# A change to a kernel

A Trainium2 kernel in Tile for eight cores. Each change is traced through the code before it is run; then its result is given, and at the end why.

## The inputs

From the reference program:

~~~python
kernel_name = 'mk_vit_tower_d1_tok_img1024_r4_d50052'
~~~

The reference program's inputs, by name, type and shape, before any split over the cores:

~~~text
x: bfloat16 [16, 256, 256, 1]
L0_tok_Wa: bfloat16 [1024, 1]
L0_tok_ba: bfloat16 [1]
L0_tok_Wd1: bfloat16 [3072, 3]
L0_tok_bd1: bfloat16 [3]
L0_tok_Wd2: bfloat16 [12288, 3]
L0_tok_bd2: bfloat16 [3]
L0_tok_Wd3: bfloat16 [49152, 3]
L0_tok_bd3: bfloat16 [3]
L0_attn_Wq: bfloat16 [256, 256]
L0_attn_bq: bfloat16 [256]
L0_attn_Wk: bfloat16 [256, 256]
L0_attn_bk: bfloat16 [256]
L0_attn_Wv: bfloat16 [256, 256]
L0_attn_bv: bfloat16 [256]
L0_ffn_w1: bfloat16 [1024, 256]
L0_ffn_b1: bfloat16 [1024]
L0_ffn_w2: bfloat16 [256, 1024]
L0_ffn_b2: bfloat16 [256]
~~~

## The kernel

This version passes the check below.

~~~python
import math
import numpy as np
import ml_dtypes
import concourse.tile as tile
import concourse.bass as bass
from concourse import mybir
from concourse.libnrt import PhysicalAddress
from concourse.replica_groups import logical_to_physical_core_id, get_dma_mask_from_physical
BF = mybir.dt.bfloat16
F16 = mybir.dt.float16
F32 = mybir.dt.float32
U16 = mybir.dt.uint16
I32 = mybir.dt.int32
DLIM = 1e20
ALU = mybir.AluOpType
ACTF = mybir.ActivationFunctionType
AX = mybir.AxisListType
EPS = 1e-5
def input_shard_spec():
    return {"x": (("core_a", "core_b", "hbm"), None, None, None)}
def _tables():
    cols = {}
    parts = []
    off = 0
    def add(name, a):
        nonlocal off
        full = np.zeros((128, a.shape[1]), np.float32)
        full[: a.shape[0]] = a
        cols[name] = (off, a.shape[1])
        parts.append(full)
        off += a.shape[1]
    p = np.arange(128)
    add("ident", np.eye(128))
    m2 = np.zeros((128, 128))
    m2[p, p // 2] = 1
    m2[p, 64 + p // 2] = np.where(p % 2 == 0, 1, -1)
    add("m2", m2)
    m3 = np.zeros((128, 128))
    m3[p, p // 4] = 1
    m3[p, 32 + p // 4] = np.where(p % 4 < 2, 1, -1)
    add("m3", m3)
    add("g2", (p[:, None] % 64 == np.arange(64)[None]).astype(np.float32))
    add("g3", ((p[:, None] % 32 == np.arange(32)[None]) & (p[:, None] < 64)).astype(np.float32))
    add("r1", np.full((128, 1), 0.5))
    add("r2", np.stack([0.25 * (p // 64 == i) for i in range(2)], 1))
    add("r3c", np.stack([0.125 * (p // 32 == i) for i in range(2)], 1))
    split = off
    add("i4", np.eye(128) / 4)
    add("ni4", -np.eye(128) / 4)
    add("s2", m2.T / 16)
    add("ns2", -m2.T / 16)
    add("r3", m3.T / 64)
    add("nr3", -m3.T / 64)
    bk = np.zeros((128, 2, 16))
    for ot in range(2):
        bk[p, ot, 8 * ot + p // 16] = 1
    add("bk", bk.reshape(128, 32))
    bfa = np.concatenate(parts, 1).astype(ml_dtypes.bfloat16)
    sel = np.zeros((128, 4, 7))
    sel[64:, 0, 0] = 1
    sel[:64, 1, 1] = 1
    sel[64:, 1, 2] = 1
    sel[:32, 2, 6] = 1
    sel[32:64, 2, 3] = 1
    sel[:32, 3, 4] = 1
    sel[32:64, 3, 5] = 1
    lnp = np.full((128, 2), -1e30)
    for pp in range(128):
        for s in range(2):
            t = 2 * pp + s
            n = t if t < 64 else (63 - (t - 192) if t >= 192 else 0)
            if n > 0:
                lnp[pp, s] = math.log(n)
    par = np.stack([(p % 32 < 16), (p % 32 >= 16)], 1).astype(np.float32)
    f = np.concatenate([sel.reshape(128, 28), lnp, par, np.minimum(lnp, 0)], 1).astype(np.float32)
    fo = {"sel": (0, 28), "lnp": (28, 2), "par": (30, 2), "lnp0": (32, 2)}
    wm = np.where(np.abs(p[:, None] // 32 - np.arange(256)[None] // 64) <= 1, 0.0, -1e30).astype(ml_dtypes.bfloat16)
    return bfa, cols, split, f, fo, wm
class Sched:
    LAT = 0.13
    def __init__(self, slots):
        self.ops = []
        self.w = {}
        self.r = {}
        self.slots = slots
        self.avail = {}
    def have(self, key, t):
        self.avail[key] = t
    def op(self, engs, fn, r=(), w=(), ps=(), bonus=0.0, name=""):
        k = len(self.ops)
        deps = set()
        t0 = 0.0
        for x in r:
            if x in self.w:
                deps.update(self.w[x])
            elif x in self.avail:
                t0 = max(t0, self.avail[x])
            else:
                raise KeyError(x)
            self.r.setdefault(x, set()).add(k)
        for x in w:
            deps.update(self.r.get(x, ()))
            deps.update(self.w.get(x, ()))
            self.w[x] = {k}
            self.r[x] = set()
        deps.discard(k)
        self.ops.append(dict(engs=engs, fn=fn, deps=deps, t0=t0, ps=ps, bonus=bonus, name=name))
        return k
    def run(self, free, dummy, dummy_cost, dummy_until):
        ops = self.ops
        n = len(ops)
        succ = [[] for _ in ops]
        for k, o in enumerate(ops):
            for d in o["deps"]:
                succ[d].append(k)
        pr = [0.0] * n
        for k in range(n - 1, -1, -1):
            c = min(ops[k]["engs"].values())
            pr[k] = c + max([pr[j] + self.LAT for j in succ[k]], default=0.0)
        prio = [pr[k] + ops[k]["bonus"] for k in range(n)]
        fin = [None] * n
        eng_of = [None] * n
        left = {}
        for k, o in enumerate(ops):
            for p in o["ps"]:
                left[p] = left.get(p, 0) + 1
        slot_free = {s: 0.0 for s in self.slots}
        order = []
        todo = set(range(n))
        def ready(k, e):
            o = ops[k]
            t = o["t0"]
            for d in o["deps"]:
                if fin[d] is None:
                    return None
                t = max(t, fin[d] + (0.0 if e == "T" and eng_of[d] == "T" else self.LAT))
            for p in o["ps"]:
                if p.slot is None:
                    c = [slot_free[s] for s in p.allowed if slot_free[s] is not None]
                    if not c:
                        return None
                    t = max(t, min(c))
            return t
        while todo:
            cand = []
            for k in todo:
                for e, c in ops[k]["engs"].items():
                    t = ready(k, e)
                    if t is not None:
                        cand.append((max(t, free[e]), e, k, c))
            if not cand:
                raise RuntimeError("stuck: " + str([ops[k]["name"] for k in sorted(todo)][:20]))
            best = {}
            for st, e, k, c in cand:
                if k not in best or st + c < best[k]:
                    best[k] = st + c
            cand = [x for x in cand if x[0] + x[3] <= best[x[2]] + 0.05]
            tmin = min(x[0] for x in cand)
            now = [x for x in cand if x[0] <= tmin + 1e-9]
            now.sort(key=lambda x: (-prio[x[2]], x[0] + x[3]))
            st, e, k, c = now[0]
            alt = [x for x in cand if x[1] == e and prio[x[2]] > prio[k] + 0.3 and x[0] < st + 0.4 * c]
            if alt:
                alt.sort(key=lambda x: (x[0], -prio[x[2]]))
                st, e, k, c = alt[0]
            if e == "T" and st < dummy_until:
                while free["T"] + dummy_cost <= st - 0.02:
                    order.append(("dummy", "T"))
                    free["T"] += dummy_cost
            for p in ops[k]["ps"]:
                if p.slot is None:
                    c_ = [(slot_free[s], s) for s in p.allowed if slot_free[s] is not None]
                    p.slot = min(c_)[1]
                    slot_free[p.slot] = None
            fin[k] = st + c
            eng_of[k] = e
            free[e] = st + c
            for p in ops[k]["ps"]:
                left[p] -= 1
                p.last = max(p.last, fin[k])
                if left[p] == 0:
                    slot_free[p.slot] = p.last + self.LAT
            todo.discard(k)
            order.append((k, e))
        for k, e in order:
            if k == "dummy":
                dummy()
            else:
                ops[k]["fn"](e)
        return max(f for f in fin)
class Direct:
    def op(self, engs, fn, r=(), w=(), ps=(), bonus=0.0, name=""):
        for p in ps:
            if p.slot is None:
                p.slot = p.allowed[0]
        fn(next(iter(engs)))
class PS:
    def __init__(self, allowed):
        self.allowed = allowed
        self.slot = None
        self.last = 0.0
        self.tile = None
def kernel(tc, ins, outs):
    nc = tc.nc
    out = outs[0]
    x = ins["x"]
    g = lambda k: ins["L0_" + k]
    POOL, SP, ACT = mybir.EngineType.Pool, mybir.EngineType.SP, mybir.EngineType.Activation
    V, S, P, T = nc.vector, nc.scalar, nc.gpsimd, nc.tensor
    bfa, cols, split, ff, fo, wm = _tables()
    wm_d = nc.inline_tensor(wm)
    tab_d = nc.inline_tensor(bfa)
    tabf_d = nc.inline_tensor(ff)
    with tc.sbuf_pool(name="c", bufs=1) as cp, tc.psum_pool(name="pp", bufs=1) as pp, \
            tc.manual_schedule(engines={mybir.EngineType.PE, ACT, mybir.EngineType.DVE, POOL}):
        ct = lambda shape, dt, name: cp.tile(shape, dt, name=name)
        ct2 = lambda shape, dt, name: [cp.tile(shape, dt, name=f"{name}{k}") for k in range(2)]
        SLOTS = {"sp0": 2, "sp1": 2, "pv0": 1, "sm0": 1, "sm1": 1}
        sch = Sched(list(SLOTS))
        op = sch.op
        def psv(p, shape, dt=F32):
            if p.tile is None:
                nb = SLOTS[p.slot]
                p.tile = pp.tile([128, 512 * nb], F32, tag=p.slot, name=p.slot)
            v = p.tile[:]
            n = 1
            for s_ in shape[1:]:
                n *= s_
            if dt != F32:
                v = v.bitcast(dt)
            v = v[0:shape[0], 0:n]
            if len(shape) > 2:
                names = "abcd"[: len(shape) - 1]
                kw = {names[i]: shape[1 + i] for i in range(len(names))}
                v = v.rearrange("p (" + " ".join(names) + ") -> p " + " ".join(names), **kw)
            return v
        def copy(e, o, i):
            if e == "S":
                S.copy(out=o, in_=i)
            elif e == "V":
                V.tensor_copy(out=o, in_=i)
            else:
                P.tensor_copy(out=o, in_=i)
        def scopy(e, o, i, k):
            if e == "S":
                S.activation(o, i, ACTF.Copy, scale=k)
            else:
                (V if e == "V" else P).tensor_scalar(out=o, in0=i, scalar1=k, scalar2=None, op0=ALU.mult)
        EN = {"V": V, "P": P}
        TOK = ("sm0", "sm1", "pv0")
        BIG = ("sp0", "sp1")
        SM = ("sm0", "sm1")
        xt = ct([128, 2, 2, 256], BF, "xt")
        tab = ct([128, bfa.shape[1]], BF, "tab")
        tabf = ct([128, ff.shape[1]], F32, "tabf")
        wd3 = ct([128, 3, 384], BF, "wd3")
        wd2 = ct([128, 2, 192], BF, "wd2")
        wd1 = ct([128, 2, 96], BF, "wd1")
        wa = ct([128, 32], BF, "wa")
        biasb = ct([128, 2, 12], BF, "biasb")
        wqkv = ct([128, 3, 2, 256], BF, "wqkv")
        w1s = ct([128, 8, 256], BF, "w1s")
        w2s = ct([128, 2, 1024], BF, "w2s")
        bkr = ct([2, 128], BF, "bkr")
        bpad = ct([128, 1536], BF, "bpad")
        b2r = ct([128, 256], BF, "b2r")
        b2b = ct([128, 256], F16, "b2b")
        epsb = ct([128, 1], F32, "epsb")
        warm = ct([128, 512], BF, "warm")
        c256 = ct([128, 128], BF, "c256")
        c025 = ct([128, 256], BF, "c025")
        onesb = ct([128, 128], BF, "onesb")
        ones1 = ct([128, 128], F32, "ones1")
        t3 = ct([128, 2, 128], BF, "t3")
        nc.sync.dma_start(out=xt[:, 0], in_=x[0].rearrange("(p s) c o -> p s (c o)", p=128))
        nc.scalar.dma_start(out=xt[:, 1], in_=x[1].rearrange("(p s) c o -> p s (c o)", p=128))
        nc.sync.dma_start(out=wd3[:], in_=g("tok_Wd3").rearrange("(t p c) k -> p t (c k)", t=3, p=128))
        nc.scalar.dma_start(out=tab[:, 0:split], in_=tab_d[:, 0:split])
        S.preload_act_table_set("natural_log_exp_and_others")
        V.memset(warm[:], 0.0)
        V.memset(t3[:], 0.0)
        P.memset(wd2[0:64, 0, :], 0.0)
        P.memset(wd1[0:32, 0, :], 0.0)
        P.memset(wd1[64:128], 0.0)
        P.memset(wa[32:64], 0.0)
        P.memset(wa[64:128], 0.0)
        P.memset(biasb[:], 0.0)
        P.memset(biasb[0:1, :, 11:12], -1e30)
        nc.sync.dma_start(out=wd2[64:128, 0, :], in_=g("tok_Wd2")[0:4096].rearrange("(p c) k -> p (c k)", p=64))
        nc.sync.dma_start(out=wd2[:, 1, :], in_=g("tok_Wd2")[4096:].rearrange("(p c) k -> p (c k)", p=128))
        nc.scalar.dma_start(out=wd1[32:64, 0, :], in_=g("tok_Wd1")[0:1024].rearrange("(p c) k -> p (c k)", p=32))
        nc.scalar.dma_start(out=wd1[0:64, 1, :], in_=g("tok_Wd1")[1024:].rearrange("(p c) k -> p (c k)", p=64))
        nc.scalar.dma_start(out=wa[0:32], in_=g("tok_Wa").rearrange("(p c) k -> p (c k)", p=32))
        for k, sl in (("bd3", (0, 3)), ("bd2", (3, 6)), ("bd1", (6, 9)), ("ba", (9, 10))):
            nc.gpsimd.dma_start(out=biasb[0:1, :, sl[0]:sl[1]], in_=g("tok_" + k)[None, None, :].broadcast_to([1, 2, sl[1] - sl[0]]))
        nc.gpsimd.dma_start(out=tabf[:], in_=tabf_d[:])
        P.memset(ones1[:], 1.0)
        P.memset(epsb[:], EPS)
        P.memset(bpad[:].bitcast(F32), 0.0)
        for i, k in enumerate("qkv"):
            nc.sync.dma_start(out=wqkv[:, i], in_=g("attn_W" + k).rearrange("(t p) e -> p t e", p=128))
        nc.sync.dma_start(out=tab[:, split:], in_=tab_d[:, split:])
        nc.sync.dma_start(out=w2s[:], in_=g("ffn_w2").rearrange("(t p) e -> p t e", p=128))
        nc.sync.dma_start(out=w1s[:], in_=g("ffn_w1").rearrange("(t p) e -> p t e", p=128))
        nc.sync.dma_start(out=bkr[:], in_=g("attn_bk").rearrange("(t p) -> t p", p=128))
        nc.sync.dma_start(out=bpad[0:1, 0:256], in_=g("attn_bq")[None, :])
        nc.sync.dma_start(out=bpad[0:1, 256:512], in_=g("attn_bv")[None, :])
        nc.sync.dma_start(out=bpad[0:1, 512:1536], in_=g("ffn_b1")[None, :])
        nc.sync.dma_start(out=b2r[:], in_=g("ffn_b2")[None, :].broadcast_to([128, 256]))
        P.memset(c025[:], 0.25)
        P.memset(onesb[:], 1.0)
        P.memset(c256[:], 256.0)
        for k, t in dict(x0=2.4, x1=2.9, wd3=3.9, tab=4.2, wd2=4.7, wd1=5.5, wa=6.5, biasb=5.2, tabf=5.5, wq=5.2, wk=6.1, wv=6.5, tab2=7.4,
                         w2s=9.0, w1s=10.6, bkr=11.0, bpad=11.6, b2r=12.0).items():
            sch.have(k, t)
        c = lambda n: tab[:, cols[n][0]:cols[n][0] + cols[n][1]]
        cf = lambda n: tabf[:, fo[n][0]:fo[n][0] + fo[n][1]]
        ident = c("ident")
        dm = pp.tile([128, 512], F32, tag="dm", name="dm")
        def dummy():
            T.matmul(dm[:], warm[:, 0:128], warm[:], start=True, stop=True)
        for k in range(9):
            dummy()
        rr = ct([128, 2, 2, 256], BF, "rr")
        c1 = ct([128, 2, 4, 128], BF, "c1")
        t2 = ct([128, 2, 2, 64], BF, "t2")
        c2 = ct([128, 2, 2, 64], BF, "c2")
        c3 = ct([128, 2, 128], BF, "c3")
        t3v = t3[:, :, 0:64].rearrange("p t (i c) -> p t i c", i=2)
        a1 = c1[:, :, 0]
        AS = (ALU.add, ALU.subtract)
        def tt(e, o, a, b, f):
            EN[e].tensor_tensor(out=o, in0=a, in1=b, op=f)
        B0 = 40.0
        for i in range(2):
            for k in range(2):
                op({"V": 0.2}, lambda e, i=i, k=k: tt(e, rr[:, i, k], xt[:, i, 0], xt[:, i, 1], AS[k]), r=[f"x{i}"], w=[f"rr{i}{k}"], bonus=B0)
            op({"V": 0.335}, lambda e, i=i: tt(e, c1[:, i, 0:2], rr[:, i, :, 0::2], rr[:, i, :, 1::2], ALU.add),
               r=[f"rr{i}0", f"rr{i}1"], w=[f"c1a{i}"], bonus=B0 + 1)
            op({"V": 0.335}, lambda e, i=i: tt(e, c1[:, i, 2:4], rr[:, i, :, 0::2], rr[:, i, :, 1::2], ALU.subtract),
               r=[f"rr{i}0", f"rr{i}1"], w=[f"c1b{i}"], bonus=B0)
        for k in range(2):
            op({"V": 0.2}, lambda e, k=k: tt(e, t2[:, k], a1[:, :, 0::2], a1[:, :, 1::2], AS[k]), r=["c1a0", "c1a1"], w=[f"t2{k}"], bonus=B0 + 1)
        for k in range(2):
            op({"V": 0.135}, lambda e, k=k: tt(e, t3v[:, k], t2[:, 0, :, 0::2], t2[:, 0, :, 1::2], AS[k]), r=["t20"], w=[f"t3{k}"], bonus=B0 + 1)
        p23 = PS(TOK)
        p2 = lambda: psv(p23, [128, 512])[:, 0:256]
        p3 = lambda: psv(p23, [128, 512])[:, 256:512]
        op({"T": 0.22}, lambda e: (T.matmul(p2(), c("m2"), t2[:], start=True, stop=True),
                                   T.matmul(p3(), c("m3"), t3[:], start=True, stop=True)),
           r=["t20", "t21", "t30", "t31", "tab"], w=["p23"], ps=[p23], bonus=B0)
        op({"S": 0.27, "V": 0.33}, lambda e: copy(e, c2[:].rearrange("p t i c -> p (t i c)"), p2()), r=["p23"], w=["c2"], ps=[p23], bonus=B0)
        op({"S": 0.27, "V": 0.33}, lambda e: copy(e, c3[:].rearrange("p t c -> p (t c)"), p3()), r=["p23"], w=["c3"], ps=[p23], bonus=B0)
        wT = ct([128, 3, 2, 256], BF, "wT")
        w1T = ct([128, 2, 1024], BF, "w1T")
        w2T = ct([128, 8, 256], BF, "w2T")
        colb = ct([128, 2], F32, "colb")
        bkd = ct([128, 2, 16], BF, "bkd")
        w2q = ct([128, 8, 256], F16, "w2q")
        w2t = ct([128, 8, 256], BF, "w2t")
        w2c = ct([128, 8, 256], BF, "w2c")
        ptq = PS(BIG)
        for i in range(3):
            def f(e, i=i):
                pq = psv(ptq, [128, 3, 2, 256], BF)
                for et in range(2):
                    for ot in range(2):
                        T.transpose(pq[:, i, et, ot * 128:(ot + 1) * 128], wqkv[:, i, ot, et * 128:(et + 1) * 128], ident)
            op({"T": 0.22}, f, r=["w" + "qkv"[i], "tab"], w=[f"ptq{i}"], ps=[ptq], bonus=20)
        op({"S": 0.48, "V": 0.6}, lambda e: scopy(e, wT[:, 0], psv(ptq, [128, 3, 2, 256], BF)[:, 0], 0.25), r=["ptq0", "ptq1", "ptq2"], w=["wT0"], ps=[ptq], bonus=12)
        for i in (1, 2):
            op({"S": 0.48, "V": 0.6}, lambda e, i=i: copy(e, wT[:, i], psv(ptq, [128, 3, 2, 256], BF)[:, i]), r=["ptq0", "ptq1", "ptq2"], w=[f"wT{i}"], ps=[ptq], bonus=12)
        ptw2 = PS(BIG)
        for hf in range(2):
            def f(e, hf=hf):
                pq = psv(ptw2, [128, 8, 256], BF)
                for k in range(4 * hf, 4 * hf + 4):
                    for dt_ in range(2):
                        T.transpose(pq[:, k, dt_ * 128:(dt_ + 1) * 128], w2s[:, dt_, k * 128:(k + 1) * 128], ident)
            op({"T": 0.43}, f, r=["w2s", "tab"], w=[f"ptw2{hf}"], ps=[ptw2], bonus=18)
        for hf in range(2):
            r = slice(4 * hf, 4 * hf + 4)
            op({"S": 0.9, "V": 1.13}, lambda e, r=r: scopy(e, w2T[:, r], psv(ptw2, [128, 8, 256], BF)[:, r], 256.0),
               r=[f"ptw2{hf}"], w=[f"w2T{hf}"], ps=[ptw2], bonus=10)
        for k in range(4):
            r = slice(2 * k, 2 * k + 2)
            op({"V": 0.2}, lambda e, r=r: V.tensor_single_scalar(out=w2t[:, r].bitcast(U16), in_=w2T[:, r].bitcast(U16), scalar=0x7F80, op=ALU.bitwise_and),
               r=[f"w2T{k // 2}"], w=[f"w2t{k}"], bonus=3)
            op({"V": 0.2, "P": 0.55}, lambda e, r=r: EN[e].tensor_scalar(out=w2t[:, r], in0=w2t[:, r], scalar1=24.0, scalar2=96.0, op0=ALU.mult, op1=ALU.max),
               r=[f"w2t{k}"], w=[f"w2tt{k}"], bonus=3)
            for h_ in range(2):
                r1 = slice(2 * k + h_, 2 * k + h_ + 1)
                op({"V": 0.2, "P": 0.63}, lambda e, r=r1: tt(e, w2c[:, r], w2T[:, r], w2t[:, r], ALU.add), r=[f"w2tt{k}", f"w2T{k // 2}"], w=[f"w2c{k}{h_}"], bonus=3)
                op({"V": 0.2, "P": 0.63}, lambda e, r=r1: tt(e, w2q[:, r], w2c[:, r], w2t[:, r], ALU.subtract), r=[f"w2c{k}{h_}", f"w2tt{k}"], w=[f"w2q{2 * k + h_}"], bonus=3)
        for et in range(2):
            ptw1 = PS(BIG + SM)
            def f(e, et=et, ptw1=ptw1):
                pq = psv(ptw1, [128, 1024], BF)
                for k in range(8):
                    T.transpose(pq[:, k * 128:(k + 1) * 128], w1s[:, k, et * 128:(et + 1) * 128], ident)
            op({"T": 0.43}, f, r=["w1s", "tab"], w=[f"ptw1{et}"], ps=[ptw1], bonus=12)
            op({"S": 0.9, "V": 1.13}, lambda e, et=et, ptw1=ptw1: scopy(e, w1T[:, et], psv(ptw1, [128, 1024], BF), 256.0), r=[f"ptw1{et}"], w=[f"w1T{et}"], ps=[ptw1], bonus=5)
        pbk = PS(TOK)
        op({"T": 0.05}, lambda e: T.transpose(psv(pbk, [128, 2], BF), bkr[:], tab[0:2, 0:2]), r=["bkr", "tab"], w=["pbk"], ps=[pbk], bonus=10)
        op({"S": 0.06, "V": 0.07}, lambda e: copy(e, colb[:], psv(pbk, [128, 2], BF)), r=["pbk"], w=["colb"], ps=[pbk], bonus=10)
        op({"P": 0.2, "V": 0.1}, lambda e: tt(e, bkd[:], c("bk").rearrange("p (t h) -> p t h", t=2), colb[:][:, :, None].broadcast_to([128, 2, 16]), ALU.mult),
           r=["colb", "tab2"], w=["bkd"], bonus=10)
        op({"V": 0.13, "P": 0.35}, lambda e: copy(e, b2b[:], b2r[:]), r=["b2r"], w=["b2b"])
        mk1 = ct([128, 2, 128, 3], BF, "mk1")
        mk2 = ct([128, 64, 3], BF, "mk2")
        mk3 = ct([128, 32, 3], BF, "mk3")
        mk4 = ct([128, 32], BF, "mk4")
        for i in range(2):
            g1 = PS(TOK)
            def f(e, i=i, g1=g1):
                for t in range(3):
                    T.matmul(psv(g1, [128, 128, 3]), c1[:, i, 1 + t, :], wd3[:, t, :], start=t == 0, stop=t == 2)
            op({"T": 0.48}, f, r=[f"c1a{i}", f"c1b{i}", "wd3"], w=[f"g1{i}"], ps=[g1], bonus=B0)
            op({"V": 0.47}, lambda e, i=i, g1=g1: tt(e, mk1[:, i], psv(g1, [128, 128, 3]), ident[:, :, None].broadcast_to([128, 128, 3]), ALU.mult),
               r=[f"g1{i}", "tab"], w=[f"mk1{i}"], ps=[g1], bonus=B0)
        g23 = PS(TOK)
        gv = lambda: psv(g23, [128, 320])
        g2 = lambda: gv()[:, 0:192].rearrange("p (n k) -> p n k", k=3)
        g3 = lambda: gv()[:, 192:288].rearrange("p (n k) -> p n k", k=3)
        g4 = lambda: gv()[:, 288:320]
        def f(e):
            for t in range(2):
                T.matmul(g2(), c2[:, t].rearrange("p i c -> p (i c)"), wd2[:, t, :], start=t == 0, stop=t == 1)
            for t in range(2):
                T.matmul(g3(), c3[:, t], wd1[:, t], start=t == 0, stop=t == 1)
            T.matmul(g4(), c3[:, 0], wa[:], start=True, stop=True)
        op({"T": 0.27}, f, r=["c2", "c3", "wd2", "wd1", "wa"], w=["g23"], ps=[g23], bonus=B0)
        op({"V": 0.27}, lambda e: tt(e, mk2[:], g2(), c("g2")[:, :, None].broadcast_to([128, 64, 3]), ALU.mult), r=["g23", "tab"], w=["mk2"], ps=[g23], bonus=B0)
        op({"V": 0.17}, lambda e: tt(e, mk3[:], g3(), c("g3")[:, :, None].broadcast_to([128, 32, 3]), ALU.mult), r=["g23", "tab"], w=["mk3"], ps=[g23], bonus=B0)
        op({"V": 0.1}, lambda e: tt(e, mk4[:], g4(), c("g3"), ALU.mult), r=["g23", "tab"], w=["mk4"], ps=[g23], bonus=B0)
        o1 = PS(TOK)
        o1v = lambda: psv(o1, [128, 2, 12])
        def f(e):
            T.matmul(o1v(), warm[:, 0:128], biasb[:], start=True, stop=False)
            for i in range(2):
                for k in range(3):
                    T.matmul(o1v()[:, i, k:k + 1], mk1[:, i, :, k], c("r1"), start=False, stop=False)
            for k in range(3):
                T.matmul(o1v()[0:64, :, 3 + k], mk2[:, :, k], c("r2"), start=False, stop=False)
            for k in range(4):
                T.matmul(o1v()[0:32, :, 6 + k], mk3[:, :, k] if k < 3 else mk4[:], c("r3c"), start=False, stop=False)
            T.matmul(o1v(), ident, biasb[:], start=False, stop=True)
        op({"T": 0.6}, f, r=["mk10", "mk11", "mk2", "mk3", "mk4", "biasb", "tab"], w=["o1"], ps=[o1], bonus=B0)
        acc = ct([128, 2, 12], F32, "acc")
        op({"V": 0.09}, lambda e: copy(e, acc[:], o1v()), r=["o1"], w=["acc"], ps=[o1], bonus=B0)
        lg = PS(TOK)
        op({"T": 0.15}, lambda e: T.matmul(psv(lg, [128, 2, 12]), ones1[:], acc[:], start=True, stop=True), r=["acc"], w=["lg"], ps=[lg], bonus=B0)
        lg8 = lambda: psv(lg, [128, 8, 3])
        mx = ct([128, 8], F32, "mx")
        ex = ct([128, 8, 3], F32, "ex")
        dn = ct([128, 8], F32, "dn")
        op({"V": 0.09}, lambda e: V.tensor_reduce(out=mx[:], in_=lg8(), axis=AX.X, op=ALU.max), r=["lg"], w=["mx"], ps=[lg], bonus=B0)
        op({"V": 0.09}, lambda e: tt(e, ex[:], lg8(), mx[:][:, :, None].broadcast_to([128, 8, 3]), ALU.subtract), r=["lg", "mx"], w=["ex0"], ps=[lg], bonus=B0)
        op({"S": 0.11}, lambda e: S.activation(ex[:], ex[:], ACTF.Exp), r=["ex0"], w=["ex1"], bonus=B0)
        op({"V": 0.09}, lambda e: V.tensor_reduce(out=dn[:], in_=ex[:], axis=AX.X, op=ALU.add), r=["ex1"], w=["dn0"], bonus=B0)
        op({"V": 0.12}, lambda e: V.reciprocal(out=dn[:], in_=dn[:]), r=["dn0"], w=["dn"], bonus=B0)
        op({"V": 0.09}, lambda e: tt(e, ex[:], ex[:], dn[:][:, :, None].broadcast_to([128, 8, 3]), ALU.mult), r=["dn", "ex1"], w=["ex"], bonus=B0)
        selp = ct([128, 2, 4, 7], F32, "selp")
        sc = ct([128, 2, 4], F32, "sc")
        e12 = ex[:].rearrange("p (i g) k -> p i (g k)", i=2)
        op({"V": 0.13}, lambda e: tt(e, selp[:], e12[:, :, None, 3:10].broadcast_to([128, 2, 4, 7]),
                                     cf("sel").rearrange("p (s k) -> p s k", s=4)[:, None].broadcast_to([128, 2, 4, 7]), ALU.mult),
           r=["ex", "tabf"], w=["selp"], bonus=B0 - 1)
        op({"V": 0.13}, lambda e: V.tensor_reduce(out=sc[:], in_=selp[:], axis=AX.X, op=ALU.add), r=["selp"], w=["sc"], bonus=B0 - 1)
        c1w = ct([128, 2, 3, 128], BF, "c1w")
        c2w = ct([128, 2, 2, 64], BF, "c2w")
        c3w = ct([128, 2, 2, 32], BF, "c3w")
        h1 = ct([128, 2, 2, 256], BF, "h1")
        for i in range(2):
            bi = B0 - 2 - 8 * i
            for t in range(3):
                op({"V": 0.165, "S": 0.3}, lambda e, i=i, t=t: scopy(e, c1w[:, i, t], c1[:, i, 1 + t], e12[:, i, t:t + 1]),
                   r=["ex", f"c1a{i}", f"c1b{i}"], w=[f"c1w{i}{t}"], bonus=bi)
            op({"V": 0.2}, lambda e, i=i: tt(e, c2w[:, i], c2[:, :, i], sc[:, i, 0:2][:, :, None].broadcast_to([128, 2, 64]), ALU.mult),
               r=["sc", "c2"], w=[f"c2w{i}"], bonus=bi)
            op({"V": 0.14}, lambda e, i=i: tt(e, c3w[:, i], c3[:, :, 32 * i:32 * i + 32], sc[:, i, 2:4][:, :, None].broadcast_to([128, 2, 32]), ALU.mult),
               r=["sc", "c3"], w=[f"c3w{i}"], bonus=bi)
            hp = PS(TOK)
            hpv = lambda j, hp=hp: psv(hp, [128, 2, 512 // 2 // j, j])
            b_ = lambda a, n, j: a[:, None, :, None].broadcast_to([128, 2, n, j])
            def f0(e, hp=hp):
                T.matmul(psv(hp, [128, 512]), warm[:, 0:128], warm[:], start=True, stop=False)
            def f1(e, i=i, hpv=hpv):
                hv2 = hpv(2)
                d1 = c1w[:, i, 0][:, :, None].broadcast_to([128, 128, 2])
                T.matmul(hv2[:, 0], c("i4"), d1, start=False, stop=False)
                T.matmul(hv2[:, 1], c("ni4"), d1, start=False, stop=False)
                dv = c1w[:, i, 1][:, None, :].broadcast_to([128, 2, 128])
                T.matmul(hv2[:, :, :, 0], c("i4"), dv, start=False, stop=False)
                T.matmul(hv2[:, :, :, 1], c("ni4"), dv, start=False, stop=False)
                for s in range(2):
                    for j in range(2):
                        T.matmul(hv2[:, s, :, j], c("i4") if s == j else c("ni4"), c1w[:, i, 2], start=False, stop=False)
            def f2(e, i=i, hpv=hpv):
                hv4 = hpv(4)
                T.matmul(hv4[:, :, :, 0:2], c("s2"), b_(c2w[:, i, 1], 64, 2), start=False, stop=False)
                T.matmul(hv4[:, :, :, 2:4], c("ns2"), b_(c2w[:, i, 1], 64, 2), start=False, stop=False)
                T.matmul(hv4, c("s2"), b_(c2w[:, i, 0], 64, 4), start=False, stop=False)
            def f3(e, i=i, hpv=hpv):
                hv8 = hpv(8)
                T.matmul(hv8[:, :, :, 0:4], c("r3"), b_(c3w[:, i, 1], 32, 4), start=False, stop=False)
                T.matmul(hv8[:, :, :, 4:8], c("nr3"), b_(c3w[:, i, 1], 32, 4), start=False, stop=False)
                T.matmul(hv8, c("r3"), b_(c3w[:, i, 0], 32, 8), start=False, stop=True)
            op({"T": 0.21}, f0, r=["ex0"], w=[f"h1p{i}"], ps=[hp], bonus=bi)
            op({"T": 0.64}, f1, r=[f"c1w{i}0", f"c1w{i}1", f"c1w{i}2", "tab2"], w=[f"h1p{i}"], ps=[hp], bonus=bi)
            op({"T": 0.43}, f2, r=[f"c2w{i}", "tab2"], w=[f"h1p{i}"], ps=[hp], bonus=bi)
            op({"T": 0.43}, f3, r=[f"c3w{i}", "tab2"], w=[f"h1p{i}"], ps=[hp], bonus=bi)
            for s in range(2):
                op({"S": 0.27, "V": 0.33}, lambda e, i=i, s=s, hp=hp: copy(e, h1[:, i, s], psv(hp, [128, 2, 256])[:, s]), r=[f"h1p{i}"], w=[f"h1{i}{s}"], ps=[hp], bonus=bi)
        NPB = 4
        pbuf = [ct([128, 2, 640], BF, f"pbuf{k}") for k in range(NPB)]
        vaug = [ct([128, 2, 16, 17], BF, f"vaug{k}") for k in range(2)]
        for k in range(NPB):
            op({"P": 0.56}, lambda e, k=k: P.memset(pbuf[k][:].rearrange("p j c -> p (j c)").bitcast(F32), 0.0), w=[f"pb{k}"], bonus=5)
        for k in range(2):
            op({"P": 0.14}, lambda e, k=k: P.memset(vaug[k][:, :, :, 16:17], 1.0), w=[f"vo{k}"], bonus=5)
        h2 = ct([128, 2, 2, 256], BF, "h2")
        ob = ct([128, 4, 256], BF, "ob")
        xn = ct2([128, 2, 256], BF, "xn")
        xTa = ct2([128, 2, 256], BF, "xTa")
        qT = ct2([128, 2, 2, 128], BF, "qT")
        kA = ct2([128, 2, 256], BF, "kA")
        kB = ct2([128, 2, 256], BF, "kB")
        kXs = [[kA[0], kB[0]], [kA[1], kB[1]]]
        ez = ct2([128, 2, 16], F32, "ez")
        def ln_ops(op, tag, srcs, dsts, dkeys, skeys, bonus):
            ns = len(srcs)
            st = ct([128, ns, 6], F32, "st" + tag)
            mv = ct([128, ns, 2], F32, "mv" + tag)
            rs = ct([128, ns], F32, "rs" + tag)
            for s in range(ns):
                op({"V": 0.335}, lambda e, s=s: V.bn_stats(out=st[:, s], in_=srcs[s]), r=[skeys[s]], w=[f"st{tag}{s}"], bonus=bonus)
            for s in range(ns):
                op({"V": 0.075}, lambda e, s=s: V.bn_aggr(out=mv[:, s], in_=st[:, s]), r=[f"st{tag}{s}"], w=[f"mv{tag}{s}"], bonus=bonus)
            op({"S": 0.19}, lambda e: S.activation(rs[:], mv[:, :, 1], ACTF.Ln, bias=epsb[:]), r=[f"mv{tag}{s}" for s in range(ns)], w=[f"rl{tag}"], bonus=bonus + 2)
            op({"S": 0.1}, lambda e: S.activation(rs[:], rs[:], ACTF.Exp, scale=-0.5), r=[f"rl{tag}"], w=[f"rs{tag}"], bonus=bonus + 2)
            for s in range(ns):
                op({"V": 0.26, "P": 0.45}, lambda e, s=s: EN[e].tensor_scalar(out=dsts[s], in0=srcs[s], scalar1=mv[:, s, 0:1], scalar2=rs[:, s:s + 1], op0=ALU.subtract, op1=ALU.mult),
                   r=[skeys[s], f"rs{tag}", f"mv{tag}{s}"], w=[dkeys[s]], bonus=bonus)
        UB = 5.0
        for i in range(2):
            bi = 4 * UB - 2 * UB * i + 1
            ln_ops(op, f"a{i}", [h1[:, i, s] for s in range(2)], [xn[i][:, s] for s in range(2)], [f"xn{i}{s}" for s in range(2)], [f"h1{i}{s}" for s in range(2)], bi)
            pta = PS(SM)
            for s in range(2):
                def f(e, i=i, s=s, pta=pta):
                    pt = psv(pta, [128, 2, 256], BF)
                    for et in range(2):
                        T.transpose(pt[:, et].rearrange("p (c s j) -> p c s j", c=4, s=2)[:, :, s], xn[i][:, s, et * 128:(et + 1) * 128], ident)
                op({"T": 0.11}, f, r=[f"xn{i}{s}"], w=[f"pta{i}{s}"], ps=[pta], bonus=bi)
            op({"S": 0.48, "V": 0.6}, lambda e, i=i, pta=pta: copy(e, xTa[i][:], psv(pta, [128, 2, 256], BF)), r=[f"pta{i}0", f"pta{i}1"], w=[f"xTa{i}"], ps=[pta], bonus=bi)
            kp = PS(SM)
            def f(e, i=i, kp=kp):
                for ot in range(2):
                    for et in range(2):
                        T.matmul(psv(kp, [128, 2, 256])[:, ot], wT[:, 1, et, ot * 128:(ot + 1) * 128], xTa[i][:, et], start=et == 0, stop=et == 1)
            op({"T": 0.43}, f, r=[f"xTa{i}", "wT1"], w=[f"kp{i}"], ps=[kp], bonus=bi)
            for b in range(2):
                op({"V": 0.66, "S": 0.58}, lambda e, i=i, b=b, kp=kp: scopy(e, kXs[i][b][:], psv(kp, [128, 2, 256]), cf("par")[:, b:b + 1]),
                   r=[f"kp{i}", "tabf"], w=[f"k{b}{i}"], ps=[kp], bonus=bi)
            qp = PS(SM)
            def f(e, i=i, qp=qp):
                xq = xTa[i][:].rearrange("p e (c s j) -> p e s c j", c=4, s=2)
                for ot in range(2):
                    for et in range(2):
                        T.matmul(psv(qp, [128, 2, 256])[:, ot], wT[:, 0, et, ot * 128:(ot + 1) * 128], xq[:, et], start=et == 0, stop=False)
                    T.matmul(psv(qp, [128, 2, 256])[:, ot], bpad[:, ot * 128:(ot + 1) * 128], c025[:], start=False, stop=True)
            op({"T": 0.64}, f, r=[f"xTa{i}", "wT0", "bpad"], w=[f"qp{i}"], ps=[qp], bonus=bi)
            op({"S": 0.48, "V": 0.6}, lambda e, i=i, qp=qp: copy(e, qT[i][:].rearrange("p o s t -> p (o s t)"), psv(qp, [128, 512])), r=[f"qp{i}"], w=[f"qT{i}"], ps=[qp], bonus=bi)
            vp = PS(SM)
            def f(e, i=i, vp=vp):
                for kt in range(2):
                    for et in range(2):
                        T.matmul(psv(vp, [128, 2, 256])[:, kt], xTa[i][:, et, kt * 128:(kt + 1) * 128], wT[:, 2, et, :], start=et == 0, stop=False)
                    T.matmul(psv(vp, [128, 2, 256])[:, kt], onesb[:], bpad[:, 256:512], start=False, stop=True)
            op({"T": 0.64}, f, r=[f"xTa{i}", "wT2", "bpad"], w=[f"vp{i}"], ps=[vp], bonus=bi - 3)
            op({"V": 0.6, "S": 0.5}, lambda e, i=i, vp=vp: copy(e, vaug[i][:, :, :, 0:16], psv(vp, [128, 2, 16, 16])), r=[f"vp{i}", f"vo{i}"], w=[f"va{i}"], ps=[vp], bonus=bi - 3)
            zp = PS(SM)
            def f(e, i=i, zp=zp):
                for s in range(2):
                    for ot in range(2):
                        T.matmul(psv(zp, [128, 2, 16])[:, s], qT[i][:, ot, s], bkd[:, ot], start=ot == 0, stop=ot == 1)
            op({"T": 0.15}, f, r=[f"qT{i}", "bkd"], w=[f"zp{i}"], ps=[zp], bonus=bi - 6)
            for s in range(2):
                op({"S": 0.16}, lambda e, i=i, s=s, zp=zp: S.activation(ez[i][:, s], psv(zp, [128, 2, 16])[:, s], ACTF.Exp, bias=cf("lnp")[:, s:s + 1], scale=-1.0),
                   r=[f"zp{i}", "tabf"], w=[f"ez{i}{s}"], ps=[zp], bonus=bi - 6)
        units = [(0, 0), (0, 1), (1, 0), (1, 1)]
        x2n = ct2([128, 256], BF, "x2n")
        x2T = ct2([128, 2, 128], BF, "x2T")
        hs = ct2([128, 8, 128], BF, "hs")
        tq = ct2([128, 8, 128], BF, "tq")
        cq = ct2([128, 8, 128], BF, "cq")
        hq = ct2([128, 8, 128], F16, "hq")
        o16 = ct2([128, 256], F16, "o16")
        dd = ct2([128, 16], F32, "dd")
        dr = ct2([128, 16], F32, "dr")
        chk = ct([128, 4, 16], F32, "chk")
        flg = ct([128, 4, 16], BF, "flg")
        flag = ct([1, 4], F32, "flag")
        at = ct2([128, 16, 16], BF, "at")
        def post(op, u, i, s, z, pv, pvv, bu, check):
            op({"V": 0.09}, lambda e, i=i, s=s, z=z, pvv=pvv: tt(e, dd[z][:], pvv()[:, :, 16], ez[i][:, s], ALU.add), r=[f"pv{u}", f"ez{i}{s}"], w=[f"dd{z}"], ps=[pv], bonus=bu + 2)
            op({"V": 0.17}, lambda e, z=z: V.reciprocal(out=dr[z][:], in_=dd[z][:]), r=[f"dd{z}"], w=[f"dr{z}"], bonus=bu + 2)
            op({"V": 0.335}, lambda e, z=z, pvv=pvv: tt(e, at[z][:], pvv()[:, :, 0:16], dr[z][:][:, :, None].broadcast_to([128, 16, 16]), ALU.mult),
               r=[f"dr{z}", f"pv{u}"], w=[f"at{z}"], ps=[pv], bonus=bu + 2)
            if check:
                op({"V": 0.09, "P": 0.15}, lambda e, u=u, z=z: tt(e, chk[:, u], dd[z][:], dr[z][:], ALU.add), r=[f"dr{z}", f"dd{z}"], w=[f"chk{u}"], bonus=bu)
            op({"V": 0.2, "P": 0.65}, lambda e, i=i, s=s, z=z: tt(e, h2[:, i, s], h1[:, i, s], at[z][:].rearrange("p h d -> p (h d)"), ALU.add),
               r=[f"at{z}", f"h1{i}{s}"], w=[f"h2{u}"], bonus=bu)
            ln_ops(op, f"b{u}", [h2[:, i, s]], [x2n[z][:]], [f"x2n{z}"], [f"h2{u}"], bu)
            ptb = PS(SM)
            def f(e, z=z, ptb=ptb):
                for et in range(2):
                    T.transpose(psv(ptb, [128, 2, 128], BF)[:, et], x2n[z][:, et * 128:(et + 1) * 128], ident)
            op({"T": 0.11}, f, r=[f"x2n{z}"], w=[f"ptb{u}"], ps=[ptb], bonus=bu)
            op({"S": 0.27, "V": 0.33}, lambda e, z=z, ptb=ptb: copy(e, x2T[z][:], psv(ptb, [128, 2, 128], BF)), r=[f"ptb{u}"], w=[f"x2T{z}"], ps=[ptb], bonus=bu)
            for q4 in range(2):
                hp_ = PS(SM)
                def f(e, q4=q4, z=z, hp_=hp_):
                    hv = psv(hp_, [128, 4, 128])
                    for k in range(4):
                        ht = q4 * 4 + k
                        for et in range(2):
                            T.matmul(hv[:, k], w1T[:, et, ht * 128:(ht + 1) * 128], x2T[z][:, et], start=et == 0, stop=False)
                        T.matmul(hv[:, k], bpad[:, 512 + ht * 128:512 + (ht + 1) * 128], c256[:], start=False, stop=True)
                op({"T": 0.64}, f, r=[f"x2T{z}", "w1T0", "w1T1", "bpad"], w=[f"hp{u}{q4}"], ps=[hp_], bonus=bu)
                r = slice(4 * q4, 4 * q4 + 4)
                def f(e, z=z, r=r, hp_=hp_):
                    if e == "S":
                        S.activation(hs[z][:, r], psv(hp_, [128, 4, 128]), ACTF.Relu)
                    else:
                        V.tensor_scalar(out=hs[z][:, r], in0=psv(hp_, [128, 4, 128]), scalar1=0.0, scalar2=None, op0=ALU.max)
                op({"S": 0.48, "V": 0.6}, f, r=[f"hp{u}{q4}"], w=[f"hs{z}{q4}"], ps=[hp_], bonus=bu)
                op({"V": 0.2}, lambda e, z=z, r=r: V.tensor_single_scalar(out=tq[z][:, r].bitcast(U16), in_=hs[z][:, r].bitcast(U16), scalar=0x7F80, op=ALU.bitwise_and),
                   r=[f"hs{z}{q4}"], w=[f"tm{z}{q4}"], bonus=bu)
                op({"V": 0.2, "P": 0.55}, lambda e, z=z, r=r: EN[e].tensor_scalar(out=tq[z][:, r], in0=tq[z][:, r], scalar1=24.0, scalar2=96.0, op0=ALU.mult, op1=ALU.max),
                   r=[f"tm{z}{q4}"], w=[f"tq{z}{q4}"], bonus=bu)
                op({"V": 0.335, "P": 1.1}, lambda e, z=z, r=r: tt(e, cq[z][:, r], hs[z][:, r], tq[z][:, r], ALU.add), r=[f"hs{z}{q4}", f"tq{z}{q4}"], w=[f"cq{z}{q4}"], bonus=bu)
                op({"V": 0.335, "P": 1.1}, lambda e, z=z, r=r: tt(e, hq[z][:, r], cq[z][:, r], tq[z][:, r], ALU.subtract), r=[f"cq{z}{q4}", f"tq{z}{q4}"], w=[f"hq{z}{q4}"], bonus=bu)
            po = PS(SM)
            for q4 in range(2):
                def f(e, q4=q4, z=z, po=po):
                    for ht in range(4 * q4, 4 * q4 + 4):
                        T.matmul(psv(po, [128, 256]), hq[z][:, ht], w2q[:, ht], start=ht == 0, stop=ht == 7)
                op({"T": 0.43}, f, r=[f"hq{z}{q4}", f"hs{z}1"] + [f"w2q{k}" for k in range(4 * q4, 4 * q4 + 4)], w=[f"po{u}"], ps=[po], bonus=bu)
            op({"V": 0.335}, lambda e, z=z, po=po: V.scalar_tensor_tensor(out=o16[z][:], in0=psv(po, [128, 256]), scalar=2.0 ** -16, in1=b2b[:], op0=ALU.mult, op1=ALU.add),
               r=[f"po{u}", "b2b"], w=[f"o16{z}"], ps=[po], bonus=bu)
            op({"V": 0.2, "P": 0.65}, lambda e, i=i, s=s, u=u, z=z: tt(e, ob[:, u], o16[z][:], h2[:, i, s], ALU.add), r=[f"o16{z}", f"h2{u}"], w=[f"ob{u}"], bonus=bu)
        for u, (i, s) in enumerate(units):
            bu = UB * (3 - u)
            z = u % 2
            pv = PS(("pv0",))
            pvv = lambda pv=pv: psv(pv, [128, 16, 17])
            for b in range(4):
                n = 4 * u + b
                ot, gp = b // 2, b % 2
                sp = PS(BIG)
                def f(e, i=i, s=s, ot=ot, gp=gp, sp=sp):
                    sv = psv(sp, [128, 2, 512])
                    for par in range(2):
                        for kt in range(2):
                            for j in range(2):
                                gi = gp * 2 + j
                                r = slice(32 * gi, 32 * gi + 32)
                                o = (par * 2 + kt) * 96
                                T.matmul(sv[:, j, o:o + 96], kXs[i][par][r, ot, kt * 128:(kt + 1) * 128],
                                         qT[i][r, ot, s, 32 * kt:32 * kt + 96], start=True, stop=True, tile_position=(32 * gi, 0))
                op({"T": 0.35}, f, r=[f"qT{i}", f"k0{i}", f"k1{i}"], w=[f"sp{n}"], ps=[sp], bonus=bu - 0.3 * b + 3)
                pt = pbuf[n % NPB]
                sl = pt[:].rearrange("p j (k c) -> p j k c", k=4)
                op({"S": 0.7}, lambda e, sl=sl, sp=sp: S.activation(sl[:, :, :, 32:128], psv(sp, [128, 2, 512])[:, :, 0:384].rearrange("p j (k c) -> p j k c", k=4), ACTF.Exp),
                   r=[f"sp{n}"], w=[f"pb{n % NPB}"], ps=[sp], bonus=bu - 0.3 * b + 3)
                def f(e, sl=sl):
                    P.memset(sl[0:64, :, 0::2, 96:128], 0.0)
                    P.memset(sl[64:128, :, 1::2, 32:64], 0.0)
                op({"P": 0.28}, f, w=[f"pb{n % NPB}"], bonus=bu + 3)
                def f(e, i=i, ot=ot, gp=gp, pt=pt, pvv=pvv):
                    for j in range(2):
                        for par in range(2):
                            h = 8 * ot + 2 * (gp * 2 + j) + par
                            for kt in range(2):
                                bb = (par * 2 + kt) * 160 + (32 if kt == 0 else 0)
                                T.matmul(pvv()[:, h], pt[:, j, bb:bb + 128], vaug[i][:, kt, h, :], start=kt == 0, stop=kt == 1)
                op({"T": 0.25}, f, r=[f"pb{n % NPB}", f"va{i}"], w=[f"pv{u}"], ps=[pv], bonus=bu + 2)
            post(op, u, i, s, z, pv, pvv, bu + 2, True)
        def flags(k, u0, u1):
            op({"V": 0.09}, lambda e: V.tensor_scalar(out=flg[:, u0:u1], in0=chk[:, u0:u1], scalar1=DLIM, scalar2=None, op0=ALU.is_gt),
               r=[f"chk{u}" for u in range(u0, u1)], w=[f"flg{k}"])
            fp = PS(SM)
            op({"T": 0.06}, lambda e: T.matmul(psv(fp, [1, 16 * (u1 - u0)]), onesb[:, 0:1], flg[:, u0:u1].rearrange("p u h -> p (u h)"), start=True, stop=True), r=[f"flg{k}"], w=[f"fp{k}"], ps=[fp])
            op({"V": 0.09}, lambda e: V.tensor_reduce(out=flag[:, k:k + 1], in_=psv(fp, [1, 16 * (u1 - u0)]), axis=AX.X, op=ALU.add), r=[f"fp{k}"], w=[f"flag{k}"], ps=[fp])
        wmask = ct([128, 256], BF, "wmask")
        nc.gpsimd.dma_start(out=wmask[:], in_=wm_d[:])
        def exact(u0, u1):
            dop = Direct().op
            sx = ct([128, 256], F32, "sx")
            px = ct([128, 256], BF, "px")
            pxt = ct([128, 2, 128], BF, "pxt")
            nz = ct([128, 16], F32, "nz")
            mr = ct([128, 1], F32, "mr")
            ezx = ct([128, 16], F32, "ezx")
            for u in range(u0, u1):
                i, s = units[u]
                z = u % 2
                zp = PS(("sm0",))
                zp.slot = "sm0"
                for ot in range(2):
                    T.matmul(psv(zp, [128, 16]), qT[i][:, ot, s], bkd[:, ot], start=ot == 0, stop=ot == 1)
                V.tensor_scalar(out=nz[:], in0=psv(zp, [128, 16]), scalar1=-1.0, scalar2=None, op0=ALU.mult)
                pv = PS(("pv0",))
                pv.slot = "pv0"
                pvv = lambda pv=pv: psv(pv, [128, 16, 17])
                for h in range(16):
                    ot, gi, par = h // 8, h % 8 // 2, h % 2
                    r = slice(32 * gi, 32 * gi + 32)
                    sp, tp = PS(("sp0",)), PS(("sm1",))
                    sp.slot, tp.slot = "sp0", "sm1"
                    T.matmul(psv(sp, [128, 256]), qT[i][r, ot, s], kXs[i][par][r, ot], start=True, stop=True, tile_position=(32 * gi, 0))
                    V.tensor_tensor(out=sx[:], in0=psv(sp, [128, 256]), in1=wmask[:], op=ALU.add)
                    V.tensor_scalar(out=ezx[:, h:h + 1], in0=nz[:, h:h + 1], scalar1=cf("lnp0")[:, s:s + 1], scalar2=None, op0=ALU.add)
                    V.tensor_reduce(out=mr[:], in_=sx[:], axis=AX.X, op=ALU.max)
                    V.tensor_tensor(out=mr[:], in0=mr[:], in1=ezx[:, h:h + 1], op=ALU.max)
                    V.tensor_scalar(out=mr[:], in0=mr[:], scalar1=-1.0, scalar2=None, op0=ALU.mult)
                    S.activation(px[:], sx[:], ACTF.Exp, bias=mr[:])
                    V.tensor_scalar(out=ezx[:, h:h + 1], in0=nz[:, h:h + 1], scalar1=mr[:], scalar2=cf("lnp")[:, s:s + 1], op0=ALU.add, op1=ALU.add)
                    for kt in range(2):
                        T.transpose(psv(tp, [128, 2, 128], BF)[:, kt], px[:, kt * 128:(kt + 1) * 128], ident)
                    V.tensor_copy(out=pxt[:], in_=psv(tp, [128, 2, 128], BF))
                    for kt in range(2):
                        T.matmul(pvv()[:, h], pxt[:, kt], vaug[i][:, kt, h, :], start=kt == 0, stop=kt == 1)
                S.activation(ez[i][:, s], ezx[:], ACTF.Exp)
                post(dop, u, i, s, z, pv, pvv, 0, False)
        every = ct([128, 32, 256], BF, "every")
        regs = {}
        with tc.collective(replica_groups=[list(range(8))], shared_outs=[every[:]], sems=4) as cc:
            def arms(send, recv):
                for arm in tc.SwitchCoreId([POOL, SP], n=512):
                    rank = arm.logical % 8
                    base = arm.logical - rank
                    dst = PhysicalAddress.from_phys(logical_to_physical_core_id(base, arm.node_id_4), node_id=arm.node_id_4)
                    if rank != 0:
                        mask = get_dma_mask_from_physical(arm.pa.phys, dst.phys)
                        send(lambda u: cc.remote_dma(every[:, 8 * u + rank, :], ob[:, u, :], remote_sem=cc.sems[u],
                                                     pid=dst.pnc, routing_id=dst.rid, dma_engine_mask=mask))
                    else:
                        tot = 0
                        for r in range(1, 8):
                            src = logical_to_physical_core_id(base + r, arm.node_id_4)
                            tot += bin(get_dma_mask_from_physical(src, dst.phys)).count("1")
                        recv(tot)
            def store(u, tot):
                i, s = units[u]
                ov = out[i::2].rearrange("b (p s) c -> p b s c", p=128)[:, :, s]
                cc.wait_inc(cc.sems[u], tot, acquire=[every[:, 8 * u:8 * u + 8, :]])
                nc.sync.dma_start(out=ov[:, 1:], in_=every[:, 8 * u + 1:8 * u + 8, :])
            def early(k, us):
                def f(e):
                    regs[k] = nc.values_load(flag[0:1, k:k + 1].bitcast(I32), engines=[POOL])
                    def send(go):
                        with tc.If(regs[k] == 0):
                            for u in us:
                                go(u)
                    def recv(tot):
                        if k == 0:
                            cc.wait_entry_barrier(synchronizes=[every[:]])
                        for u in us:
                            store(u, tot)
                    arms(send, recv)
                return f
            groups = [(0, 1), (2,), (3,)]
            for k, us in enumerate(groups):
                flags(k, us[0], us[-1] + 1)
                if k < 2:
                    op({"P": 2.0}, early(k, us), r=[f"flag{k}"] + [f"ob{u}" for u in us])
            est = sch.run({"V": 0.6, "S": 2.9, "P": 5.3, "T": 4.5}, dummy, 0.215, 1e9)
            print("schedule estimate", est)
            V.tensor_reduce(out=flag[:, 3:4], in_=flag[:, 0:3], axis=AX.X, op=ALU.add)
            fr = nc.values_load(flag[0:1, 3:4].bitcast(I32), engines=[mybir.EngineType.PE, ACT, mybir.EngineType.DVE, POOL])
            with tc.If(fr != 0, preferred_fallthrough_block=False):
                exact(0, 4)
            def send(go):
                for k, us in enumerate(groups[:2]):
                    with tc.If(regs[k] != 0):
                        for u in us:
                            go(u)
                go(3)
            def recv(tot):
                for i in range(2):
                    nc.sync.dma_start(out=out[i].rearrange("(p s) c -> p s c", p=128), in_=ob[:, 2 * i:2 * i + 2, :])
                store(3, tot)
            arms(send, recv)
~~~

## The check

Each version is built for the chip and then run in the instruction-level simulator with its race detector on. The run must end, and the outputs must be finite and agree with the reference within bounds. A version can fail by a data race, a semaphore race, a deadlock, NaN or inf, wrong values, a read of memory that it has not written, or a refusal by the build. The simulator fills memory that was never written with NaN and refuses most reads of bytes that still belong to an earlier tile. Tile gives a tile its slot at its first write; tiles of one tag take their slots in the order in which the code first writes them, while other ready work may be reordered; a deadlock over slots is found when the kernel is built. The race detector takes semaphore waits and drains, with what follows from them, as order. Queue order serves between TensorE's matmuls and transposes, except in the row-tile case below; on another engine it does not order a compute instruction's write after an earlier compute instruction's read, whatever the distance. It also counts as data races, when nothing orders them, two engines on one PSUM bank and 32-partition quadrant, reads included; two matmuls from different row tiles of one tiling mode into one bank and quadrant; and two Pool instructions in which different Q7 cores both read or both write the same 16 partitions, the cores being counted from each operand's start partition. A wait on an engine's compute instruction covers its earlier compute instructions. Most reads of SBUF or PSUM bytes last written under another tensor's name are refused, padding included.

## Change 1, to the kernel above

~~~diff
--- before.py
+++ after.py
@@ -739,7 +739,7 @@
         regs = {}
         with tc.collective(replica_groups=[list(range(8))], shared_outs=[every[:]], sems=4) as cc:
             def arms(send, recv):
-                for arm in tc.SwitchCoreId([POOL, SP], n=512):
+                for arm in tc.SwitchCoreId([POOL, SP] if recv else [POOL], n=512):
                     rank = arm.logical % 8
                     base = arm.logical - rank
                     dst = PhysicalAddress.from_phys(logical_to_physical_core_id(base, arm.node_id_4), node_id=arm.node_id_4)
@@ -747,7 +747,7 @@
                         mask = get_dma_mask_from_physical(arm.pa.phys, dst.phys)
                         send(lambda u: cc.remote_dma(every[:, 8 * u + rank, :], ob[:, u, :], remote_sem=cc.sems[u],
                                                      pid=dst.pnc, routing_id=dst.rid, dma_engine_mask=mask))
-                    else:
+                    elif recv:
                         tot = 0
                         for r in range(1, 8):
                             src = logical_to_physical_core_id(base + r, arm.node_id_4)
@@ -775,22 +775,20 @@
             groups = [(0, 1), (2,), (3,)]
             for k, us in enumerate(groups):
                 flags(k, us[0], us[-1] + 1)
-                if k < 2:
-                    op({"P": 2.0}, early(k, us), r=[f"flag{k}"] + [f"ob{u}" for u in us])
+                op({"P": 1.5}, early(k, us), r=[f"flag{k}"] + [f"ob{u}" for u in us])
             est = sch.run({"V": 0.6, "S": 2.9, "P": 5.3, "T": 4.5}, dummy, 0.215, 1e9)
             print("schedule estimate", est)
             V.tensor_reduce(out=flag[:, 3:4], in_=flag[:, 0:3], axis=AX.X, op=ALU.add)
             fr = nc.values_load(flag[0:1, 3:4].bitcast(I32), engines=[mybir.EngineType.PE, ACT, mybir.EngineType.DVE, POOL])
             with tc.If(fr != 0, preferred_fallthrough_block=False):
                 exact(0, 4)
-            def send(go):
-                for k, us in enumerate(groups[:2]):
-                    with tc.If(regs[k] != 0):
-                        for u in us:
-                            go(u)
-                go(3)
-            def recv(tot):
-                for i in range(2):
-                    nc.sync.dma_start(out=out[i].rearrange("(p s) c -> p s c", p=128), in_=ob[:, 2 * i:2 * i + 2, :])
-                store(3, tot)
-            arms(send, recv)
+                def send(go):
+                    for k, us in enumerate(groups):
+                        with tc.If(regs[k] != 0):
+                            for u in us:
+                                go(u)
+                arms(send, None)
+            for arm in tc.SwitchCoreId([SP], n=512):
+                if arm.logical % 8 == 0:
+                    for i in range(2):
+                        nc.sync.dma_start(out=out[i].rearrange("(p s) c -> p s c", p=128), in_=ob[:, 2 * i:2 * i + 2, :])
~~~

### Trace

**1. The hunks.**
- `tc.SwitchCoreId([POOL, SP] if recv else [POOL], n=512)`: the engine list of the switch becomes conditional. No buffer changes.
- `elif recv:`: the rank 0 arm is skipped when `recv` is None.
- `op({"P": 1.5}, early(k, us), ...)` for every k: group 2 (unit 3) gets an early send and store. It touches `flag[0:1, 2:3]`, `regs[2]`, `cc.sems[3]`, `ob[:, 3]` and `every[:, 24:32]`. The estimated cost falls from 2.0 to 1.5.
- The late `send` and `arms(send, None)` move into `tc.If(fr != 0)`, over three groups. The unconditional `go(3)` and the late `store(3, tot)` go away.
- The two DMAs of rank 0's own images move into a separate SP switch after the If.

**2. Increments on each semaphore.** The wait in `store` is `cc.wait_inc(cc.sems[u], tot, ...)`. Is each unit sent exactly once by each rank 1..7, whatever the flags are?

For u = 0, early sends when `regs[0] == 0`. The late block sends when `regs[0] != 0`, provided that `fr != 0`. u = 2 behaves the same under `regs[1]`, and u = 3 now under `regs[2]`.

A hole would be a nonzero `regs[k]` with `fr == 0`. `fr` is the bit pattern of `flag[:, 3:4]`, written by `V.tensor_reduce(out=flag[:, 3:4], in_=flag[:, 0:3], ... op=ALU.add)`. Each `flag[k]` is a sum of 0/1 comparisons, so it is non-negative. The sum is zero only if all three are zero, and +0.0 reads as integer 0. So a set `regs[k]` implies `fr != 0`, and each rank makes one send per unit on every path.

**3. Waits on each semaphore.** `store(0)` and `store(1)` come from early(0), `store(2)` from early(1), `store(3)` from early(2). The removed `recv` held the other `store(3, tot)`, so `sems[3]` still has one waiter. `tot` sums popcounts of masks over r = 1..7, the masks the senders pass as `dma_engine_mask`. With one wait per semaphore and one full count, no second group of increments can meet a wait.

**4. Does rank 0's SP block something?** SP in early(2) waits on `sems[3]` until all seven ranks have sent unit 3. A flagged rank sends it only after `exact(0, 4)`. Does any such rank need rank 0's SP first? `exact` uses T, V and S, and issues no SP DMA. Its `wmask` load is `nc.gpsimd.dma_start`, issued before early. Every SP input load is written ahead of `sch.run`. On rank 0 itself, POOL has nothing to do in the rank 0 arm of early(2), so its engines reach the If without SP. After the wait SP has only the store of unit 3 and the own-image DMAs. No circular wait appears.

**5. Entry barrier.** `if k == 0: cc.wait_entry_barrier(synchronizes=[every[:]])` stays in early(0). Could early(2) be emitted before it? early(0) needs `ob0` and `ob1`, early(2) needs `ob3` and `flag2`. All three have equal priority, no successors and no bonus, and unit 0 and 1 finish well before unit 3. `now.sort` takes higher priority first among ops startable at the same time, so a low-priority early op can be delayed by other Pool work. Two early ops ready together tie on priority and finish time, and the integer set would normally give the lower index first. early(0) therefore precedes.

**6. `regs[2]` and definition order.** `regs[k]` is filled inside `f`, which `sch.run` calls. The late `send` runs after `sch.run`, so all three keys exist; before the change only 0 and 1 were needed. The registers are loaded with `engines=[POOL]`, and the late switch runs on `[POOL]` alone. `fr` was also loaded on POOL, so POOL evaluates the outer condition. The closure `go` captures `mask`, `rank` and `dst` and is called immediately in the arm, so no late binding.

**7. Reading `ob[:, 3]` in early(2).** The op lists `ob3` and `flag2` as reads, so it comes after the `tt(e, ob[:, u], ...)` of unit 3 in emission order, whichever of V or P writes it. Tile tracks the tile access and adds the semaphore. `exact` may rewrite `ob[:, 3]` while an early remote DMA still reads it, when another group was flagged. The write is on V within the If and the reader is a tracked DMA on `ob`; units 0 to 2 had this write after read, and Tile's dependency tracking is what orders it. The bytes already sent are the valid unflagged result, so their later rewrite loses nothing.

**8. Late sends inside the If.** `exact(0, 4)` ends with V writes of `ob` through `Direct` (first key is "V"). Then POOL's remote DMA reads `ob` in the same If body. That is a cross-engine read after write, which Tile handles. Nesting is now If, switch, If; early already nests an If within a switch. Whether the builder takes a switch inside an If is not shown by any printed line. The Trainium skill does not say.

**9. The own-image DMAs.** `for arm in tc.SwitchCoreId([SP], n=512)` with `arm.logical % 8 == 0` gives the body to logical 0 only among these eight cores. It reads `ob[:, 2 * i:2 * i + 2, :]` for i = 0, 1 into `out[i]`. SP is not among the If's engines, so the V writes of `exact` must be joined before SP reads. The old code had the same crossing, from If to SP arm, and the tracked writer is still V. If the branch is not taken, the last writers are the scheduled `ob` ops, which also precede. Coverage: `ov = out[i::2]`, `ov[:, 1:]` gives images 2..15, and these two DMAs give 0 and 1. For unit 3, i = 1 and s = 1, so `every[:, 25:32]` goes to odd images 3..15, odd slots. The output is fully written.

**10. Scheduler with one more Pool op.** early(2) needs no PSUM slot and no bonus. `flags(2, 3, 4)` was already scheduled. Nothing depends on an early op, so "stuck" cannot arise from it. The cost only affects the schedule that `Sched` picks, and dependencies still hold.

**11. Weighing.** Counts, waits, register definitions and output coverage all close. The riskiest new access is early(2)'s remote read of `ob[:, 3]` against a later rewrite in `exact`; the `ob3` read entry and Tile's tracking of `ob` close it. The remaining doubt is the builder's treatment of a POOL-only switch inside an If with an empty rank 0 arm. The forecast is a pass.

Verdict before the run: it passes the check (chance of passing: 77 in 100).

### Result

The version passed the check.

## Why change 1 passed

A near version read memory that it had not written, or went out of bounds:

~~~text
concourse.bass_interp.WorkerFailure: Worker process crashed during simulation: 3 (exit code 1), 4 (exit code 1)
Worker 3 raised RuntimeError: Attempt to read data for sbuf tensor ob_212 (id: 62) accessed memory that's uninitialized
(The other workers' errors are in this exception's `raised`, and on stderr.)
~~~

From that version to this one:

~~~diff
--- before.py
+++ after.py
@@ -776,5 +776,5 @@
             for k, us in enumerate(groups):
                 flags(k, us[0], us[-1] + 1)
-                op({"P": 1.5}, early(k, us), r=[f"flag{k}"] + ([f"ob{u}" for u in us] if k < 2 else []))
+                op({"P": 1.5}, early(k, us), r=[f"flag{k}"] + [f"ob{u}" for u in us])
             est = sch.run({"V": 0.6, "S": 2.9, "P": 5.3, "T": 4.5}, dummy, 0.215, 1e9)
             print("schedule estimate", est)
~~~

The place most easily broken is the new early send of unit 3. `sch.run` calls each `fn` in the order it chose, and Tile tracks dependencies through the access history, so a read emitted before its writer has no writer to wait for. Only the `r` list tells `Sched` that the send reads `ob[:, 3]`.

`flag2` cannot stand in for it: it follows `chk3`, made from `dd` and `dr` early in `post`, while `ob3` comes after LN, both FFN matmul groups and `o16`. In this version `[f"ob{u}" for u in us]` for k = 2 adds `ob3`, so the `tt(e, ob[:, u], ...)` of unit 3 is emitted first and Tile orders the remote DMA behind it.

The near version differs only in `if k < 2 else []`, which drops that key. Its run reports `sbuf tensor ob_212` read while `uninitialized` on worker 3; worker 4 also exits, but its error is not printed. The message names no instruction. The dropped key bears on early(2) alone, and the only read of `ob` there is the remote DMA of `ob[:, 3, :]`.

The moved late sends also stay complete: each `flag` is a sum of 0/1 values, so a nonzero `regs[k]` forces `fr != 0`, and each unit is sent once. The deciding rule comes from the code, with the message confirming the effect of dropping the key.

On a chip. No chip run of this version is shown, and a pass in the simulator leaves that open.

The trace in hindsight. Step 7 decided it: early(2) lists `ob3`, so it "comes after the `tt(e, ob[:, u], ...)` of unit 3 in emission order". Step 2 rightly closes the send counts.

Step 11 is false where the read "against a later rewrite in `exact`" is closed by "the `ob3` read entry": that entry orders the send after the first write only. The rewrite is emitted after `sch.run`, so Tile's tracking alone covers it.

Step 5's "would normally give the lower index first" is a guess about set iteration; step 4's "POOL has nothing to do in the rank 0 arm" rests on unprinted code, since `cc.wait_inc` stands there and its engine is not shown. The pass settles step 8's doubt for the build: the switch inside the If is accepted.

To carry over. When a hand-scheduled op gains a buffer it reads, check that the op's read list names that buffer's final write; a flag computed earlier in the same chain does not order it.
